# A change to a kernel

A Trainium2 kernel in Tile for eight cores. Each change is traced through the code before it is run; then its result is given, and at the end why.

## The inputs

From the reference program:

~~~python
kernel_name = 'mk_adaln_d1_jaxref_r8_998096'
~~~

The reference program's inputs, by name, type and shape, before any split over the cores:

~~~text
L0_attn_x: bfloat16 [1, 2048, 128]
L0_attn_Wq: bfloat16 [128, 128]
L0_attn_Wk: bfloat16 [128, 128]
L0_attn_Wv: bfloat16 [128, 128]
L0_attn_Wo: bfloat16 [128, 128]
L0_ffn_w_g: bfloat16 [128, 8]
L0_ffn_c_fc: bfloat16 [8, 128, 512]
L0_ffn_c_proj: bfloat16 [8, 512, 128]
L0_c: bfloat16 [1, 128]
L0_wmod: bfloat16 [128, 768]
~~~

## The kernel

This version passes the check below.

~~~python
import ml_dtypes
import numpy as np
from concourse import bass, mybir
F32, BF, F16, U32 = mybir.dt.float32, mybir.dt.bfloat16, mybir.dt.float16, mybir.dt.uint32
ACT = mybir.ActivationFunctionType
ALU = mybir.AluOpType
AX = mybir.AxisListType
G8 = [list(range(8))]
BIG = 3.0e38
def input_shard_spec():
    return {"L0_attn_x": (None, ("core_a", "core_b", "hbm"), None)}
def _tables():
    q = np.arange(128)
    ch, i = q // 16, q % 16
    const = np.zeros((128, 384), np.float16)
    const[q, (7 - ch) * 16 + i] = 1.0
    const[:, 128:256] = q[:, None] < q[None]
    const[:, 256:384] = 1.0
    c32 = np.zeros((128, 16), np.float32)
    c32[:, 0:4] = (q[:, None] // 8) % 4 == np.arange(4)[None]
    c32[:, 4:8] = (q[:, None] // 32) == np.arange(4)[None]
    c32[:, 8:16] = np.arange(8)[None]
    c1 = np.concatenate([np.eye(128, dtype=np.float16).view(np.uint16), c32.view(np.uint16)], axis=1)
    inv = 1.0 / 10000.0 ** (np.arange(0, 8, 2) / 8.0)
    freq = inv[(q % 8) // 2]
    tok = 8 * (q % 16) + q // 16
    core = np.zeros((8, 128, 536), np.uint16)
    for c in range(8):
        ang = freq[:, None] * (256 * c + np.concatenate([tok, 128 + tok]))[None]
        cs = np.stack([np.cos(ang).reshape(128, 2, 128), np.sin(ang).reshape(128, 2, 128)], axis=2)
        core[c, :, 0:512] = cs.reshape(128, 512).astype(np.float16).view(np.uint16)
        core[c, :, 512:520] = np.broadcast_to((np.arange(8) < c)[None], (128, 8)).astype(np.float16).view(np.uint16)
        cm = np.where(tok[:, None] <= 8 * np.arange(16)[None] + c, BIG, 0.0)
        core[c, :, 520:536] = cm.astype(ml_dtypes.bfloat16).view(np.uint16)
    return const, c1, core
def kernel(tc, ins, outs):
    nc = tc.nc
    E = mybir.EngineType
    with tc.manual_schedule(engines={E.PE, E.Activation, E.DVE, E.Pool, E.SP}):
        _body(tc, ins, outs)
def _body(tc, ins, outs):
    nc = tc.nc
    V, S, P, T = nc.vector, nc.scalar, nc.gpsimd, nc.tensor
    x, out = ins["L0_attn_x"], outs[0]
    t_const, t_c1, t_core = _tables()
    d_const = nc.inline_tensor(t_const, name="t_const")
    d_c1 = nc.inline_tensor(t_c1, name="t_c1")
    d_core = nc.inline_tensor(t_core, name="t_core")
    U16 = mybir.dt.uint16
    with tc.sbuf_pool(name="sb", bufs=1) as sb, tc.psum_pool(name="ps", bufs=2) as ps:
        S.preload_act_table_set("natural_log_exp_and_others")
        xt = sb.tile([128, 2, 128], BF, name="xt")
        for t in range(2):
            nc.sync.dma_start(out=xt[:, t, :], in_=x[0, 128 * t : 128 * t + 128, :].rearrange("(i s) f -> s i f", s=8))
        c1 = sb.tile([128, 160], U16, name="c1")
        S.dma_start(out=c1[:], in_=d_c1[:, :])
        cc_ = sb.tile([128, 1], BF, name="c_col")
        nc.sync.dma_start(out=cc_[:], in_=ins["L0_c"][:, :].rearrange("o k -> k o"))
        wmod = sb.tile([128, 768], BF, name="wmod")
        nc.sync.dma_start(out=wmod[:], in_=ins["L0_wmod"][:, :])
        wk = sb.tile([128, 128], BF, name="wk")
        wq = sb.tile([128, 128], BF, name="wq")
        wv = sb.tile([128, 128], BF, name="wv")
        wo = sb.tile([128, 128], BF, name="wo")
        wg = sb.tile([128, 8], BF, name="wg")
        const = sb.tile([128, 384], F16, name="const")
        cfc = sb.tile([128, 8, 512], BF, name="cfc")
        cpj = sb.tile([128, 8, 4, 128], BF, name="cpj")
        core = sb.tile([128, 536], U16, name="core")
        nc.sync.dma_start(out=wk[:], in_=ins["L0_attn_Wk"][:, :])
        pid = S.partition_id()
        S.dma_start(out=core[:], in_=d_core[bass.ds(pid, 1), :, :].rearrange("o p f -> (o p) f"))
        nc.sync.dma_start(out=wq[:], in_=ins["L0_attn_Wq"][:, :])
        nc.sync.dma_start(out=wv[:], in_=ins["L0_attn_Wv"][:, :])
        nc.sync.dma_start(out=const[:], in_=d_const[:, :])
        nc.sync.dma_start(out=wo[:], in_=ins["L0_attn_Wo"][:, :])
        nc.sync.dma_start(out=wg[:], in_=ins["L0_ffn_w_g"][:, :])
        ident = c1[:, 0:128].bitcast(F16)
        c32 = c1[:, 128:160].bitcast(F32)
        trig = core[:, 0:512].bitcast(F16).rearrange("p (b v k) -> p b v k", b=2, v=2)
        rmask = core[:, 512:520].bitcast(F16)
        cm = core[:, 520:536].bitcast(BF)
        rev, low, ones = const[:, 0:128], const[:, 128:256], const[:, 256:384]
        eps = sb.tile([128, 1], F32, name="eps")
        V.memset(eps[:], 1e-5)
        addc = sb.tile([128, 4], F32, name="addc")
        V.memset(addc[:, 0:2], 0.0)
        V.memset(addc[:, 2:4], 1.0)
        mh = sb.tile([128, 1], F32, name="mh")
        V.memset(mh[:], -0.5)
        vv = sb.tile([128, 2, 16, 9], F16, name="vv")
        V.memset(vv[:, :, :, 8:9], 1.0)
        st = sb.tile([128, 2, 6], F32, name="st")
        mv = sb.tile([128, 2, 2], F32, name="mv")
        rs = sb.tile([128, 2], F32, name="rs")
        for t in range(2):
            V.bn_stats(st[:, t, :], xt[:, t, :])
        for t in range(2):
            V.bn_aggr(mv[:, t, :], st[:, t, :])
        S.activation(rs[:], mv[:, :, 1], ACT.Ln, bias=eps[:])
        S.activation(rs[:], rs[:], ACT.Exp, scale=-0.5)
        e1 = sb.tile([128, 1], F32, name="e1")
        S.activation(e1[:], cc_[:], ACT.Exp, scale=-1.0)
        sc = sb.tile([128, 1], F16, name="sc")
        V.tensor_scalar(e1[:], e1[:], 1.0, None, ALU.add)
        V.reciprocal(e1[:], e1[:])
        V.tensor_tensor(sc[:], cc_[:], e1[:], ALU.mult)
        pm = ps.tile([128, 4], F32, name="pm", tag="m")
        for n, b in enumerate((0, 3, 1, 4)):
            T.matmul(pm[:, n : n + 1], lhsT=wmod[:, 128 * b : 128 * b + 128], rhs=sc[:], start=(n == 0), stop=(n == 3), skip_group_check=True)
        mc = sb.tile([128, 4], F32, name="mc")
        sa, sbb, ca1, cb1 = (mc[:, k : k + 1] for k in range(4))
        xn = [sb.tile([128, 128], F16, name=f"xn{t}") for t in range(2)]
        hT = [sb.tile([128, 128], F16, name=f"hT{t}") for t in range(2)]
        for t in range(2):
            V.tensor_scalar(xn[t][:], xt[:, t, :], mv[:, t, 0:1], rs[:, t : t + 1], ALU.subtract, ALU.mult)
        pt = [ps.tile([128, 128], F16, name=f"pt{t}", tag="acc") for t in range(2)]
        for t in range(2):
            T.transpose(pt[t][:], xn[t][:], ident)
        V.tensor_tensor(mc[:], pm[:], addc[:], ALU.add)
        V.tensor_scalar(hT[0][:], pt[0][:], ca1, sa, ALU.mult, ALU.add)
        S.activation(hT[1][:], pt[1][:], ACT.Identity, bias=sa, scale=ca1)
        def rotated(w, nm):
            r = sb.tile([128, 128], BF, name=nm)
            P.tensor_scalar(r[:, 0:128:2], w[:, 1:128:2], -1.0, None, ALU.mult)
            P.tensor_copy(r[:, 1:128:2], w[:, 0:128:2])
            return r
        wkr, wqr = rotated(wk, "wkr"), rotated(wq, "wqr")
        pk = ps.tile([128, 2, 2, 128], F32, name="pk", tag="s")
        pq = ps.tile([128, 2, 2, 128], F32, name="pq", tag="s")
        pk1 = ps.tile([128, 2, 128], F32, name="pk1", tag="m")
        T.matmul(pk[:, 0, 0, :], lhsT=wk[:], rhs=hT[0][:], start=True, stop=False, skip_group_check=True)
        T.matmul(pk[:, 0, 1, :], lhsT=wkr[:], rhs=hT[0][:], start=False, stop=True, skip_group_check=True)
        for b in range(2):
            T.matmul(pq[:, b, 0, :], lhsT=wq[:], rhs=hT[b][:], start=(b == 0), stop=False, skip_group_check=True)
            T.matmul(pq[:, b, 1, :], lhsT=wqr[:], rhs=hT[b][:], start=False, stop=(b == 1), skip_group_check=True)
        T.matmul(pk1[:, 0, :], lhsT=wk[:], rhs=hT[1][:], start=True, stop=False, skip_group_check=True)
        T.matmul(pk1[:, 1, :], lhsT=wkr[:], rhs=hT[1][:], start=False, stop=True, skip_group_check=True)
        pv = ps.tile([128, 2, 128], F32, name="pv", tag="acc")
        for t in range(2):
            T.matmul(pv[:, t, :], lhsT=hT[t][:], rhs=wv[:], start=(t == 0), stop=(t == 1), skip_group_check=True)
        px = ps.tile([128, 2, 128], F32, name="px", tag="acc")
        for t in range(2):
            T.matmul(px[:, t, :], lhsT=xt[:, t, :], rhs=ident, start=(t == 0), stop=(t == 1), skip_group_check=True)
        kT = [sb.tile([128, 128], F16, name=f"kT{b}") for b in range(2)]
        qT = sb.tile([128, 2, 128], F16, name="qT")
        tk = [sb.tile([128, 2, 128], F16, name=f"tk{b}") for b in range(2)]
        tq = sb.tile([128, 2, 2, 128], F16, name="tq")
        V.tensor_tensor(tk[0][:], pk[:, 0, :, :], trig[:, 0, :, :], ALU.mult)
        V.tensor_tensor(kT[0][:], tk[0][:, 0, :], tk[0][:, 1, :], ALU.add)
        V.tensor_tensor(tq[:], pq[:], trig, ALU.mult)
        V.tensor_tensor(qT[:], tq[:, :, 0, :], tq[:, :, 1, :], ALU.add)
        V.tensor_tensor(tk[1][:], pk1[:], trig[:, 1, :, :], ALU.mult)
        V.tensor_tensor(kT[1][:], tk[1][:, 0, :], tk[1][:, 1, :], ALU.add)
        S.activation(vv[:, :, :, 0:8], pv[:].rearrange("p t (h e) -> p t h e", e=8), ACT.Copy)
        xT = sb.tile([128, 256], BF, name="xT")
        S.activation(xT[:], px[:].rearrange("p t k -> p (t k)"), ACT.Copy)
        K = [sb.tile([128, 8, 128], F16, name=f"K{b}") for b in range(2)]
        Vg = sb.tile([128, 8, 288], F16, name="Vg")
        Qg = sb.tile([128, 16, 16], F16, name="Qg")
        xg = sb.tile([128, 16, 16], BF, name="xg")
        with tc.collective(replica_groups=G8, shared_outs=[K[0][:], K[1][:], Vg[:], Qg[:], xg[:]], sems=5) as cc:
            s0, s1, s2, s3, s4 = cc.sems
            a2a = dict(rearrange="R p (b S i) -> S p (R b) i", sizes={"b": 2, "S": 8, "i": 16})
            n0 = cc.remote_dma_broadcast_einops(K[0][:], kT[0][:], remote_sem=s0, repeat="R p f -> S p R f")
            n2 = cc.remote_dma_broadcast_einops(Qg[:], qT[:].rearrange("p b k -> p (b k)"), remote_sem=s2, **a2a)
            n1 = cc.remote_dma_broadcast_einops(K[1][:], kT[1][:], remote_sem=s1, repeat="R p f -> S p R f")
            n3 = cc.remote_dma_broadcast_einops(Vg[:], vv[:].rearrange("p t h e -> p (t h e)"), remote_sem=s3, repeat="R p f -> S p R f")
            n4 = cc.remote_dma_broadcast_einops(xg[:], xT[:], remote_sem=s4, **a2a)
            cc.wait_inc(s0, n0, acquire=[K[0][:]])
            cc.wait_inc(s2, n2, acquire=[Qg[:]])
            cc.wait_inc(s1, n1, acquire=[K[1][:]])
            cc.wait_inc(s3, n3, acquire=[Vg[:]])
            cc.wait_inc(s4, n4, acquire=[xg[:]])
        Vb = Vg[:].rearrange("p r (b h e) -> p (r b) h e", b=2, h=16)
        Q4 = sb.tile([128, 4, 2, 8, 16], F16, name="Q4")
        def q4(t):
            for m in range(4):
                V.tensor_scalar(Q4[:, m, t, :, :], Qg[:, (7, 15)[t] : (None, 7)[t] : -1, :], c32[:, m : m + 1], None, ALU.mult)
        K4 = {}
        def k4(J):
            K4[J] = sb.tile([128, 4, 128], F16, name="K4", tag="K4", bufs=4)
            for g in range(4):
                V.tensor_scalar(K4[J][:, g, :], K[J % 2][:, J // 2, :], c32[:, 4 + g : 5 + g], None, ALU.mult)
        scb = sb.tile([128, 128], F16, name="scb")
        prow = ps.tile([128, 256], F32, name="prow", tag="m")
        g1 = sb.tile([128, 256], F32, name="g1")
        g2 = sb.tile([128, 256], F32, name="g2")
        g3 = sb.tile([128, 256], F32, name="g3")
        grow = sb.tile([128, 128], F16, name="grow")
        wog = sb.tile([128, 128], F16, name="wog")
        cpg = sb.tile([128, 8, 4, 128], F16, name="cpg")
        P.tensor_copy(scb[:], sc[:].to_broadcast([128, 128]))
        T.matmul(prow[:, 0:128], lhsT=scb[:], rhs=wmod[:, 256:384], start=True, stop=False, skip_group_check=True)
        T.matmul(prow[:, 128:256], lhsT=scb[:], rhs=wmod[:, 640:768], start=False, stop=True, skip_group_check=True)
        def gates():
            V.tensor_copy(g3[:], prow[:])
            P.tensor_scalar(g1[:], g3[:], 0.25, None, ALU.max)
            P.tensor_scalar(g2[:], g3[:], -0.25, None, ALU.min)
            P.tensor_scalar(g3[:], g3[:], 0.0, None, ALU.is_ge)
            P.tensor_tensor(g1[:], g1[:], g2[:], ALU.subtract)
            P.tensor_tensor(g1[:], g1[:], g3[:], ALU.mult)
            P.tensor_tensor(g2[:], g1[:], g2[:], ALU.add)
            P.tensor_tensor(wog[:], wo[:], g2[:, 0:128], ALU.mult)
            P.tensor_copy(grow[:], g2[:, 128:256])
        def cpscale(e):
            V.tensor_tensor(cpg[:, e, :, :], cpj[:, e, :, :], grow[:].unsqueeze(1).to_broadcast([128, 4, 128]), ALU.mult)
        acc = [ps.tile([128, 16, 9], F32, name=f"acc{t}", tag="acc") for t in range(2)]
        order = [0, 2, 4, 6, 1, 3, 5, 7, 8, 10, 12, 14, 9, 11, 13, 15]
        units = []
        for J in order:
            for t in range(2):
                n = min((8 * (t + 1) - J) * 16, 128)
                if n > 0:
                    units += [(J, t, h, n) for h in range(16)]
        chunks, cur, used = [], [], 0
        for u in units:
            if used + u[3] > 1024:
                chunks.append(cur)
                cur, used = [], 0
            cur.append((u, used))
            used += u[3]
        chunks.append(cur)
        NCH = len(chunks)
        s_t, p_t = {}, {}
        started = [False, False]
        last = {t: max(i for i, w in enumerate(units) if w[1] == t) for t in range(2)}
        def scores(ci):
            s = s_t[ci] = ps.tile([128, 1024], F32, name="s", tag="s")
            segs = []
            for (J, t, h, n), o in chunks[ci]:
                a = 0
                while a < n:
                    b = min(n, a + 512 - (o + a) % 512)
                    segs.append([J, t, h, 1, a, b, o + a, n])
                    a = b
            runs = []
            for sg in segs:
                r = runs[-1] if runs else None
                if (r and r[0] == sg[0] and r[1] == sg[1] and r[2] // 4 == sg[2] // 4 and r[4] == 0 and sg[4] == 0
                        and r[5] == r[7] and sg[5] == sg[7] and r[6] // 512 == sg[6] // 512):
                    r[3] += 1
                else:
                    runs.append(list(sg))
            seen = set()
            for J, t, h, nh, a, b, o, n in runs:
                rhs = Q4[:, h % 4 : h % 4 + nh, t, :, :].rearrange("p m c i -> p m (c i)")[:, :, a:b]
                T.matmul(s[:, o : o + nh * (b - a)], lhsT=K4[J][:, h // 4, :], rhs=rhs, start=o // 512 not in seen, stop=True, skip_group_check=True)
                seen.add(o // 512)
        def exps(ci):
            w = chunks[ci][-1][1] + chunks[ci][-1][0][3]
            p = p_t[ci] = sb.tile([128, 1024], BF, name="p", tag="p", bufs=4)
            S.activation(p[:, 0:w], s_t[ci][:, 0:w], ACT.Exp, scale=float(8 ** -0.5))
            grp = {}
            for (J, t, h, n), o in chunks[ci]:
                if J // 8 == t:
                    grp.setdefault((J, t, n), []).append(o)
            for (J, t, n), os in grp.items():
                pp = p[:, os[0] : os[-1] + n].rearrange("p (h q) -> p h q", q=n)[:, :, n - 16 : n]
                V.tensor_tensor(pp, pp, cm.unsqueeze(1).to_broadcast([128, len(os), 16]), ALU.min)
        def pvs(ci):
            p = p_t.pop(ci)
            for (J, t, h, n), o in chunks[ci]:
                T.matmul(acc[t][0:n, h, :], lhsT=p[:, o : o + n], rhs=Vb[:, J, h, :],
                         start=not started[t], stop=((J, t, h, n) == units[last[t]]), skip_group_check=True)
                started[t] = True
        x1 = [sb.tile([128, 128], F32, name=f"x1_{t}") for t in range(2)]
        h2T = [sb.tile([128, 128], F16, name=f"h2T{t}") for t in range(2)]
        oh = sb.tile([128, 2, 2, 8], F16, name="oh")
        dv = sb.tile([128, 2], F32, name="dv")
        pr = sb.tile([128, 2, 2], F32, name="pr")
        def epilogue(t):
            rl = sb.tile([128, 16], F32, name=f"rl{t}")
            V.reciprocal(rl[:], acc[t][:, :, 8])
            on = sb.tile([128, 16, 8], F16, name=f"on{t}")
            V.tensor_tensor(on[:], acc[t][:, :, 0:8], rl[:].unsqueeze(2).to_broadcast([128, 16, 8]), ALU.mult)
            yield
            po = ps.tile([128, 128], F32, name=f"po{t}", tag="m")
            T.matmul(po[:], lhsT=on[:].rearrange("p h e -> p (h e)"), rhs=rev, start=True, stop=True)
            onT = sb.tile([128, 128], F16, name=f"onT{t}")
            V.tensor_copy(onT[:], po[:])
            yield
            px1 = ps.tile([128, 128], F32, name=f"px1{t}", tag="m")
            T.matmul(px1[:], lhsT=xg[:, 8 * t : 8 * t + 8, :].rearrange("p c i -> p (c i)"), rhs=ident, start=True, stop=False)
            T.matmul(px1[:], lhsT=onT[:], rhs=wog[:], start=False, stop=True)
            st2 = sb.tile([128, 6], F32, name=f"st2{t}")
            mv2 = sb.tile([128, 2], F32, name=f"mv2{t}")
            V.bn_stats(st2[:], px1[:])
            V.bn_aggr(mv2[:], st2[:])
            r2 = sb.tile([128, 1], F32, name=f"r2{t}")
            P.tensor_scalar(r2[:], mv2[:, 1:2], 1e-5, None, ALU.add)
            P.tensor_tensor(r2[:], r2[:], mh[:], ALU.pow)
            V.tensor_copy(x1[t][:], px1[:])
            yield
            xn2 = sb.tile([128, 128], F16, name=f"xn2{t}")
            V.tensor_scalar(xn2[:], x1[t][:], mv2[:, 0:1], r2[:], ALU.subtract, ALU.mult)
            yield
            ph = ps.tile([128, 128], F16, name=f"ph{t}", tag="m")
            T.transpose(ph[:], xn2[:], ident)
            V.tensor_scalar(h2T[t][:], ph[:], cb1, sbb, ALU.mult, ALU.add)
            yield
            pl = ps.tile([128, 8], F32, name=f"pl{t}", tag="m")
            T.matmul(pl[:], lhsT=h2T[t][:], rhs=wg[:], start=True, stop=True)
            lg = sb.tile([128, 8], F32, name=f"lg{t}")
            V.tensor_copy(lg[:], pl[:])
            mx = sb.tile([128, 8], F32, name=f"mx{t}")
            mi = sb.tile([128, 8], U32, name=f"mi{t}")
            mf = sb.tile([128, 2], F32, name=f"mf{t}")
            V.max(mx[:], lg[:])
            V.max_index(mi[:], mx[:], lg[:])
            V.tensor_copy(mf[:], mi[:, 0:2])
            for k in range(2):
                V.tensor_scalar(oh[:, t, k, :], c32[:, 8:16], mf[:, k : k + 1], None, ALU.is_equal)
            V.tensor_tensor(dv[:, t : t + 1], mx[:, 0:1], mx[:, 1:2], ALU.subtract)
        lastA = max(i for i, c in enumerate(chunks) if any(u[0][1] == 0 for u in c))
        need = {}
        for i, c in enumerate(chunks):
            for u in c:
                need.setdefault(u[0][0], i)
        q4(0)
        k4(0)
        q4(1)
        scores(0)
        k4(2)
        scores(1)
        done_k = {0, 2}
        epA = None
        for ci in range(NCH):
            exps(ci)
            for J in order:
                if J not in done_k and need[J] <= ci + 4:
                    k4(J)
                    done_k.add(J)
            if ci == 1:
                gates()
            if ci >= 10 and ci < 18:
                cpscale(ci - 10)
            if ci + 2 < NCH:
                scores(ci + 2)
            if ci >= 1:
                pvs(ci - 1)
            if ci == 3:
                S.dma_start(out=cpj[:], in_=ins["L0_ffn_c_proj"][:, :, :].rearrange("e (b f) d -> f e b d", f=128))
            if ci == 5:
                S.dma_start(out=cfc[:], in_=ins["L0_ffn_c_fc"][:, :, :].rearrange("e d f -> d e f"))
            if ci > lastA:
                if epA is None:
                    epA = epilogue(0)
                next(epA, None)
        for _ in epA:
            pass
        pvs(NCH - 1)
        f_t, g_t, y_t = {}, {}, {}
        def fc(t, e2):
            f = f_t[t, e2] = ps.tile([128, 2, 4, 128], F32, name="f", tag="s")
            for k in range(2):
                for b in range(4):
                    T.matmul(f[:, k, b, :], lhsT=cfc[:, 2 * e2 + k, 128 * b : 128 * b + 128], rhs=h2T[t][:], start=(b == 0), stop=(b == 3), skip_group_check=True)
        def gelu(t, e2):
            g = g_t[t, e2] = sb.tile([128, 2, 4, 128], BF, name="g", tag="g", bufs=4)
            S.activation(g[:], f_t[t, e2][:], ACT.Gelu)
        def proj(t, e2):
            if e2 % 2 == 0:
                y_t[t, e2 // 2] = ps.tile([128, 4, 128], F32, name="y", tag="acc")
            y, g = y_t[t, e2 // 2], g_t[t, e2]
            for k in range(2):
                for b in range(4):
                    T.matmul(y[:, 2 * (e2 % 2) + k, :], lhsT=g[:, k, b, :], rhs=cpg[:, 2 * e2 + k, b, :], start=(e2 % 2 == 0 and k == 0 and b == 0), stop=(b == 3), skip_group_check=True)
        ym = sb.tile([128, 2, 128], BF, name="ym")
        wt = {}
        def weigh(t, e2):
            for e in (2 * e2, 2 * e2 + 1):
                dst = ym[:, t, :] if e == 7 else x1[t][:]
                V.scalar_tensor_tensor(dst, y_t[t, e // 4][:, e % 4, :], wt[t][:, e : e + 1], x1[t][:], ALU.mult, ALU.add)
        epB = epilogue(1)
        next(epB)
        fc(0, 0)
        gelu(0, 0)
        next(epB)
        fc(0, 1)
        gelu(0, 1)
        for _ in epB:
            pass
        S.activation(dv[:], dv[:], ACT.Tanh, scale=0.5)
        V.tensor_scalar(pr[:, :, 0], dv[:], 0.5, 0.5, ALU.mult, ALU.add)
        V.tensor_scalar(pr[:, :, 1], dv[:], -0.5, 0.5, ALU.mult, ALU.add)
        og = sb.tile([128, 8, 32], F16, name="og")
        with tc.collective(replica_groups=G8, shared_outs=[og[:]], sems=1) as cc:
            (s1,) = cc.sems
            n1 = cc.remote_dma_broadcast_einops(og[:], oh[:].rearrange("p t k e -> p (t k e)"), remote_sem=s1, repeat="R p f -> S p R f")
            cc.wait_inc(s1, n1, acquire=[og[:]])
        fc(0, 2)
        gelu(0, 2)
        proj(0, 0)
        fc(0, 3)
        gelu(0, 3)
        proj(0, 1)
        tot = sb.tile([128, 2, 2, 8], F16, name="tot")
        ogm = sb.tile([128, 8, 32], F16, name="ogm")
        with nc.allow_low_precision("counts up to 8 are exact in float16"):
            V.tensor_reduce(tot[:].rearrange("p t k e -> p (t k e)"), og[:].rearrange("p r f -> p f r"), AX.X, ALU.add)
        V.tensor_tensor(ogm[:], og[:], rmask.unsqueeze(2).to_broadcast([128, 8, 32]), ALU.mult)
        fc(1, 0)
        gelu(1, 0)
        pkk = ps.tile([128, 2, 2, 8], F32, name="pkk", tag="m")
        pkf = pkk[:].rearrange("p t k e -> p (t k e)")
        T.matmul(pkf, lhsT=low, rhs=tot[:].rearrange("p t k e -> p (t k e)"), start=True, stop=False, skip_group_check=True)
        T.matmul(pkk[:, 1, :, :], lhsT=ones, rhs=tot[:, 0, :, :], start=False, stop=False, skip_group_check=True)
        for t in range(2):
            T.matmul(pkk[:, :, 1, :], lhsT=ones, rhs=tot[:, t : t + 1, 0, :].to_broadcast([128, 2, 8]), start=False, stop=False, skip_group_check=True)
        for r in range(8):
            T.matmul(pkf, lhsT=ident, rhs=ogm[:, r, :], start=False, stop=(r == 7), skip_group_check=True)
        kp = sb.tile([128, 2, 2, 8], F32, name="kp")
        V.scalar_tensor_tensor(kp[:], pkk[:], 639.5, oh[:], ALU.is_lt, ALU.mult)
        for t in range(2):
            w_ = wt[t] = sb.tile([128, 8], F32, name=f"w{t}")
            V.tensor_scalar(w_[:], kp[:, t, 0, :], pr[:, t, 0:1], None, ALU.mult)
            V.scalar_tensor_tensor(w_[:], kp[:, t, 1, :], pr[:, t, 1:2], w_[:], ALU.mult, ALU.add)
        proj(0, 2)
        weigh(0, 0)
        weigh(0, 1)
        fc(1, 1)
        gelu(1, 1)
        proj(0, 3)
        weigh(0, 2)
        weigh(0, 3)
        yg = [sb.tile([128, 8, 128], BF, name=f"yg{t}") for t in range(2)]
        ov = out[0, :, :].rearrange("(t p c) f -> t p c f", t=2, c=8)
        def finish(t):
            with tc.collective(replica_groups=G8, shared_outs=[yg[t][:]], sems=1) as cc:
                (s1,) = cc.sems
                n1 = cc.remote_dma_broadcast_einops(yg[t][:], ym[:, t, :], remote_sem=s1, repeat="R p f -> S p R f")
                cc.wait_inc(s1, n1, acquire=[yg[t][:]])
            nc.sync.dma_start(out=ov[t], in_=yg[t][:])
        finish(0)
        fc(1, 2)
        gelu(1, 2)
        proj(1, 0)
        weigh(1, 0)
        fc(1, 3)
        gelu(1, 3)
        proj(1, 1)
        weigh(1, 1)
        proj(1, 2)
        weigh(1, 2)
        proj(1, 3)
        weigh(1, 3)
        finish(1)
~~~

## The check

Each version is built for the chip and then run in the instruction-level simulator with its race detector on. The run must end, and the outputs must be finite and agree with the reference within bounds. A version can fail by a data race, a semaphore race, a deadlock, NaN or inf, wrong values, a read of memory that it has not written, or a refusal by the build. The simulator fills memory that was never written with NaN and refuses most reads of bytes that still belong to an earlier tile. Tile gives a tile its slot at its first write; tiles of one tag take their slots in the order in which the code first writes them, while other ready work may be reordered; a deadlock over slots is found when the kernel is built. The race detector takes semaphore waits and drains, with what follows from them, as order. Queue order serves between TensorE's matmuls and transposes, except in the row-tile case below; on another engine it does not order a compute instruction's write after an earlier compute instruction's read, whatever the distance. It also counts as data races, when nothing orders them, two engines on one PSUM bank and 32-partition quadrant, reads included; two matmuls from different row tiles of one tiling mode into one bank and quadrant; and two Pool instructions in which different Q7 cores both read or both write the same 16 partitions, the cores being counted from each operand's start partition. A wait on an engine's compute instruction covers its earlier compute instructions. Most reads of SBUF or PSUM bytes last written under another tensor's name are refused, padding included.

## Change 1, to the kernel above

~~~diff
--- before.py
+++ after.py
@@ -12,6 +12,7 @@
 def _tables():
     q = np.arange(128)
     ch, i = q // 16, q % 16
+    tok = 8 * i + ch
     const = np.zeros((128, 384), np.float16)
     const[q, (7 - ch) * 16 + i] = 1.0
     const[:, 128:256] = q[:, None] < q[None]
@@ -20,10 +21,11 @@
     c32[:, 0:4] = (q[:, None] // 8) % 4 == np.arange(4)[None]
     c32[:, 4:8] = (q[:, None] // 32) == np.arange(4)[None]
     c32[:, 8:16] = np.arange(8)[None]
-    c1 = np.concatenate([np.eye(128, dtype=np.float16).view(np.uint16), c32.view(np.uint16)], axis=1)
+    perm = np.zeros((128, 128), np.float16)
+    perm[tok, q] = 1.0
+    c1 = np.concatenate([perm.view(np.uint16), c32.view(np.uint16), np.eye(128, dtype=np.float16).view(np.uint16)], axis=1)
     inv = 1.0 / 10000.0 ** (np.arange(0, 8, 2) / 8.0)
     freq = inv[(q % 8) // 2]
-    tok = 8 * (q % 16) + q // 16
     core = np.zeros((8, 128, 536), np.uint16)
     for c in range(8):
         ang = freq[:, None] * (256 * c + np.concatenate([tok, 128 + tok]))[None]
@@ -50,9 +52,8 @@
     with tc.sbuf_pool(name="sb", bufs=1) as sb, tc.psum_pool(name="ps", bufs=2) as ps:
         S.preload_act_table_set("natural_log_exp_and_others")
         xt = sb.tile([128, 2, 128], BF, name="xt")
-        for t in range(2):
-            nc.sync.dma_start(out=xt[:, t, :], in_=x[0, 128 * t : 128 * t + 128, :].rearrange("(i s) f -> s i f", s=8))
-        c1 = sb.tile([128, 160], U16, name="c1")
+        nc.sync.dma_start(out=xt[:], in_=x[0, :, :].rearrange("(t p) f -> p t f", p=128))
+        c1 = sb.tile([128, 288], U16, name="c1")
         S.dma_start(out=c1[:], in_=d_c1[:, :])
         cc_ = sb.tile([128, 1], BF, name="c_col")
         nc.sync.dma_start(out=cc_[:], in_=ins["L0_c"][:, :].rearrange("o k -> k o"))
@@ -75,7 +76,8 @@
         nc.sync.dma_start(out=const[:], in_=d_const[:, :])
         nc.sync.dma_start(out=wo[:], in_=ins["L0_attn_Wo"][:, :])
         nc.sync.dma_start(out=wg[:], in_=ins["L0_ffn_w_g"][:, :])
-        ident = c1[:, 0:128].bitcast(F16)
+        perm = c1[:, 0:128].bitcast(F16)
+        ident = c1[:, 160:288].bitcast(F16)
         c32 = c1[:, 128:160].bitcast(F32)
         trig = core[:, 0:512].bitcast(F16).rearrange("p (b v k) -> p b v k", b=2, v=2)
         rmask = core[:, 512:520].bitcast(F16)
@@ -90,6 +92,13 @@
         V.memset(mh[:], -0.5)
         vv = sb.tile([128, 2, 16, 9], F16, name="vv")
         V.memset(vv[:, :, :, 8:9], 1.0)
+        wz = sb.tile([128, 512], F16, name="wz")
+        V.memset(wz[:], 0.0)
+        pw = ps.tile([128, 1024], F32, name="pw", tag="s")
+        def warm(n):
+            for k in range(n):
+                T.matmul(pw[:, 0:512], lhsT=wz[:, 0:128], rhs=wz[:], start=True, stop=True)
+        warm(9)
         st = sb.tile([128, 2, 6], F32, name="st")
         mv = sb.tile([128, 2, 2], F32, name="mv")
         rs = sb.tile([128, 2], F32, name="rs")
@@ -97,10 +106,10 @@
             V.bn_stats(st[:, t, :], xt[:, t, :])
         for t in range(2):
             V.bn_aggr(mv[:, t, :], st[:, t, :])
+        e1 = sb.tile([128, 1], F32, name="e1")
+        S.activation(e1[:], cc_[:], ACT.Exp, scale=-1.0)
         S.activation(rs[:], mv[:, :, 1], ACT.Ln, bias=eps[:])
         S.activation(rs[:], rs[:], ACT.Exp, scale=-0.5)
-        e1 = sb.tile([128, 1], F32, name="e1")
-        S.activation(e1[:], cc_[:], ACT.Exp, scale=-1.0)
         sc = sb.tile([128, 1], F16, name="sc")
         V.tensor_scalar(e1[:], e1[:], 1.0, None, ALU.add)
         V.reciprocal(e1[:], e1[:])
@@ -114,9 +123,9 @@
         hT = [sb.tile([128, 128], F16, name=f"hT{t}") for t in range(2)]
         for t in range(2):
             V.tensor_scalar(xn[t][:], xt[:, t, :], mv[:, t, 0:1], rs[:, t : t + 1], ALU.subtract, ALU.mult)
-        pt = [ps.tile([128, 128], F16, name=f"pt{t}", tag="acc") for t in range(2)]
-        for t in range(2):
-            T.transpose(pt[t][:], xn[t][:], ident)
+        pt = [ps.tile([128, 128], F32, name=f"pt{t}", tag="acc") for t in range(2)]
+        for t in range(2):
+            T.matmul(pt[t][:], lhsT=xn[t][:], rhs=perm, start=True, stop=True)
         V.tensor_tensor(mc[:], pm[:], addc[:], ALU.add)
         V.tensor_scalar(hT[0][:], pt[0][:], ca1, sa, ALU.mult, ALU.add)
         S.activation(hT[1][:], pt[1][:], ACT.Identity, bias=sa, scale=ca1)
@@ -125,6 +134,10 @@
             P.tensor_scalar(r[:, 0:128:2], w[:, 1:128:2], -1.0, None, ALU.mult)
             P.tensor_copy(r[:, 1:128:2], w[:, 0:128:2])
             return r
+        mm = sb.tile([128, 4, 128], F16, name="mm")
+        gm = sb.tile([128, 4, 128], F16, name="gm")
+        P.tensor_copy(mm[:], c32[:, 0:4].unsqueeze(2).to_broadcast([128, 4, 128]))
+        P.tensor_copy(gm[:], c32[:, 4:8].unsqueeze(2).to_broadcast([128, 4, 128]))
         wkr, wqr = rotated(wk, "wkr"), rotated(wq, "wqr")
         pk = ps.tile([128, 2, 2, 128], F32, name="pk", tag="s")
         pq = ps.tile([128, 2, 2, 128], F32, name="pq", tag="s")
@@ -141,7 +154,7 @@
             T.matmul(pv[:, t, :], lhsT=hT[t][:], rhs=wv[:], start=(t == 0), stop=(t == 1), skip_group_check=True)
         px = ps.tile([128, 2, 128], F32, name="px", tag="acc")
         for t in range(2):
-            T.matmul(px[:, t, :], lhsT=xt[:, t, :], rhs=ident, start=(t == 0), stop=(t == 1), skip_group_check=True)
+            T.matmul(px[:, t, :], lhsT=xt[:, t, :], rhs=perm, start=(t == 0), stop=(t == 1), skip_group_check=True)
         kT = [sb.tile([128, 128], F16, name=f"kT{b}") for b in range(2)]
         qT = sb.tile([128, 2, 128], F16, name="qT")
         tk = [sb.tile([128, 2, 128], F16, name=f"tk{b}") for b in range(2)]
@@ -175,13 +188,12 @@
         Vb = Vg[:].rearrange("p r (b h e) -> p (r b) h e", b=2, h=16)
         Q4 = sb.tile([128, 4, 2, 8, 16], F16, name="Q4")
         def q4(t):
-            for m in range(4):
-                V.tensor_scalar(Q4[:, m, t, :, :], Qg[:, (7, 15)[t] : (None, 7)[t] : -1, :], c32[:, m : m + 1], None, ALU.mult)
+            qs = Qg[:, (7, 15)[t] : (None, 7)[t] : -1, :].unsqueeze(1).to_broadcast([128, 4, 8, 16])
+            V.tensor_tensor(Q4[:, :, t, :, :], qs, mm[:].rearrange("p m (c i) -> p m c i", c=8), ALU.mult)
         K4 = {}
         def k4(J):
             K4[J] = sb.tile([128, 4, 128], F16, name="K4", tag="K4", bufs=4)
-            for g in range(4):
-                V.tensor_scalar(K4[J][:, g, :], K[J % 2][:, J // 2, :], c32[:, 4 + g : 5 + g], None, ALU.mult)
+            V.tensor_tensor(K4[J][:], K[J % 2][:, J // 2, :].unsqueeze(1).to_broadcast([128, 4, 128]), gm[:], ALU.mult)
         scb = sb.tile([128, 128], F16, name="scb")
         prow = ps.tile([128, 256], F32, name="prow", tag="m")
         g1 = sb.tile([128, 256], F32, name="g1")
@@ -206,7 +218,7 @@
         def cpscale(e):
             V.tensor_tensor(cpg[:, e, :, :], cpj[:, e, :, :], grow[:].unsqueeze(1).to_broadcast([128, 4, 128]), ALU.mult)
         acc = [ps.tile([128, 16, 9], F32, name=f"acc{t}", tag="acc") for t in range(2)]
-        order = [0, 2, 4, 6, 1, 3, 5, 7, 8, 10, 12, 14, 9, 11, 13, 15]
+        order = [0, 6, 4, 2, 7, 5, 3, 1, 14, 12, 10, 15, 13, 11, 9, 8]
         units = []
         for J in order:
             for t in range(2):
@@ -288,8 +300,7 @@
             V.bn_stats(st2[:], px1[:])
             V.bn_aggr(mv2[:], st2[:])
             r2 = sb.tile([128, 1], F32, name=f"r2{t}")
-            P.tensor_scalar(r2[:], mv2[:, 1:2], 1e-5, None, ALU.add)
-            P.tensor_tensor(r2[:], r2[:], mh[:], ALU.pow)
+            P.scalar_tensor_tensor(r2[:], mv2[:, 1:2], 1e-5, mh[:], ALU.add, ALU.pow)
             V.tensor_copy(x1[t][:], px1[:])
             yield
             xn2 = sb.tile([128, 128], F16, name=f"xn2{t}")
@@ -317,13 +328,12 @@
         for i, c in enumerate(chunks):
             for u in c:
                 need.setdefault(u[0][0], i)
+        k4(0)
         q4(0)
-        k4(0)
+        scores(0)
         q4(1)
-        scores(0)
-        k4(2)
         scores(1)
-        done_k = {0, 2}
+        done_k = {0}
         epA = None
         for ci in range(NCH):
             exps(ci)
@@ -368,32 +378,42 @@
                     T.matmul(y[:, 2 * (e2 % 2) + k, :], lhsT=g[:, k, b, :], rhs=cpg[:, 2 * e2 + k, b, :], start=(e2 % 2 == 0 and k == 0 and b == 0), stop=(b == 3), skip_group_check=True)
         ym = sb.tile([128, 2, 128], BF, name="ym")
         wt = {}
+        xo = [sb.tile([128, 128], F32, name=f"xo{t}") for t in range(2)]
         def weigh(t, e2):
             for e in (2 * e2, 2 * e2 + 1):
-                dst = ym[:, t, :] if e == 7 else x1[t][:]
-                V.scalar_tensor_tensor(dst, y_t[t, e // 4][:, e % 4, :], wt[t][:, e : e + 1], x1[t][:], ALU.mult, ALU.add)
+                ye, we = y_t[t, e // 4][:, e % 4, :], wt[t][:, e : e + 1]
+                if e == 1:
+                    V.tensor_scalar(xo[t][:], ye, we, None, ALU.mult)
+                else:
+                    a = (x1, xo)[e % 2][t]
+                    V.scalar_tensor_tensor(a[:], ye, we, a[:], ALU.mult, ALU.add)
+            if e2 == 3:
+                V.tensor_tensor(ym[:, t, :], x1[t][:], xo[t][:], ALU.add)
         epB = epilogue(1)
         next(epB)
         fc(0, 0)
         gelu(0, 0)
-        next(epB)
         fc(0, 1)
         gelu(0, 1)
+        next(epB)
+        next(epB)
+        next(epB)
+        fc(0, 2)
+        gelu(0, 2)
+        next(epB)
+        proj(0, 0)
         for _ in epB:
             pass
-        S.activation(dv[:], dv[:], ACT.Tanh, scale=0.5)
-        V.tensor_scalar(pr[:, :, 0], dv[:], 0.5, 0.5, ALU.mult, ALU.add)
-        V.tensor_scalar(pr[:, :, 1], dv[:], -0.5, 0.5, ALU.mult, ALU.add)
         og = sb.tile([128, 8, 32], F16, name="og")
         with tc.collective(replica_groups=G8, shared_outs=[og[:]], sems=1) as cc:
             (s1,) = cc.sems
             n1 = cc.remote_dma_broadcast_einops(og[:], oh[:].rearrange("p t k e -> p (t k e)"), remote_sem=s1, repeat="R p f -> S p R f")
             cc.wait_inc(s1, n1, acquire=[og[:]])
-        fc(0, 2)
-        gelu(0, 2)
-        proj(0, 0)
         fc(0, 3)
         gelu(0, 3)
+        S.activation(dv[:], dv[:], ACT.Tanh, scale=0.5)
+        V.tensor_scalar(pr[:, :, 0], dv[:], 0.5, 0.5, ALU.mult, ALU.add)
+        V.tensor_scalar(pr[:, :, 1], dv[:], -0.5, 0.5, ALU.mult, ALU.add)
         proj(0, 1)
         tot = sb.tile([128, 2, 2, 8], F16, name="tot")
         ogm = sb.tile([128, 8, 32], F16, name="ogm")
~~~

### Trace

1. Hunks in order.
 - `_tables`: `tok` moves up; `perm` is new; c1 becomes perm | c32 | eye, 288 columns.
 - x comes in one DMA in natural token order.
 - `perm` and `ident` are views of c1.
 - `wz`, `pw` (tag "s") and `warm(9)` are added.
 - `e1` Exp moves ahead of Ln.
 - `pt` becomes F32, written by matmul with `perm`; `px` uses `perm`.
 - Pool fills `mm` and `gm`; `q4` and `k4` become single Vector `tensor_tensor` ops.
 - `order` is new, with a new prologue and `done_k`.
 - `r2` becomes one Pool `scalar_tensor_tensor`.
 - `weigh` splits into `x1` and `xo`.
 - The tail order of `epB`, `fc`, `gelu`, `proj` and Tanh changes.

2. Permutation. Before, row q = s*16+i of `xt` held token 8i+s, which is `tok[q]`. Now row p holds token p, and `perm[tok, q] = 1.0` gives `pt[f,q]` = sum over p of xn[p,f]·perm[p,q] = xn[tok[q],f]. For q=17, ch=1 and i=1, so token 9, as before. `px` follows the same rule, and trig and cm still use `tok`. The statistics are per row and stay with their rows.

3. c1 offsets. c32 is 16 F32, or 32 U16, at 128:160; byte 256 is a multiple of 4. The eye starts at 160. Later users of `ident` (`ph`, `px1`, `pkf`) want the true identity and get it. `xg` holds permuted tokens as before, so `px1` is unchanged. The tile and the table both have 288 columns.

4. `pt` in F32 takes 512 B of a 2 KiB bank. `hT[0]` reads one PSUM tensor with SBUF scalars, which is legal.

5. `pw` is 4 KiB, two banks of tag "s"; two slots make 4 banks, plus 2 for "m" and 2 for "acc": 8. Does `pw` starve anyone? `pk` takes the other slot and `pq` takes `pw`'s after nine matmuls, all on TensorE, where the Trainium skill's PSUM page says writes land in issue order. `wz` is fully memset, and `pw` is never read.

6. `mm` and `gm`: Pool reads SBUF c1 and writes SBUF, both starting at partition 0, so each Q7 core stays in its own partitions. Does `qs` fit? Its free dims are (0,4), (-16,8), (1,16): three. The Trainium skill lists `s3s3d3_tt` as three 3-D patterns, with partitions counted apart, so it fits. The output `Q4[:, :, t]` merges to (256,4),(1,128). Values are products with 0/1 and exact. `k4` has two free dims. The reads of `mm` and `gm` cross engines, and Tile gives the semaphores.

7. Chunks with the new `order`, packed by `used + u[3] > 1024`. J=0: chunks 0–3. J=6 starts in 4, J=4 in 6, J=2 in 9, J=7 in 13, J=5 in 15, J=3 in 18, J=1 in 21 and ends in 25. J=14: 25. J=12: 26. J=10: 27–28. J=15: 28. J=13: 28–29. J=11: 29–30. J=9: 30–32. J=8: 32–34. NCH=35. The last t=0 unit is in 23, so `lastA` = 23.

8. Is a K4 always built before use? `need[J] <= ci + 4` builds J=6 at ci=0, and `scores(4)` comes at ci=2. `scores(1)` needs only J=0, t=0, and Q4 half 1 is first needed in chunk 2. The prologue is sound.

9. Does K4 with `bufs=4` deadlock? The fifth tile waits for the one four places back.
 - k4(7) comes at ci=9 and waits for J=0, last scored in chunk 3.
 - k4(15) and k4(13) come at ci=24 and wait for J=1 and J=14, last in 25; `scores(25)` was issued at ci=23.
 - k4(11) at 25 waits for J=12, chunk 26, issued at ci=24.
 - k4(9) at 26 waits for J=10, last in chunk 28, whose `scores(28)` is written after it in the same iteration.
 - k4(8) at 28 waits for J=15, chunk 28, already issued.

10. Does k4(9) close a cycle? Vector stalls there. `scores(28)` on TensorE needs K4 of 10, 15 and 13, built by ci=24, and an "s" slot from chunk 26, freed by the Scalar Exp of `exps(26)`. That Exp needs the p slot of chunk 22, freed by `pvs(22)` at ci=23. Earlier TensorE work is `pvs(24)`, whose masks were issued at ci=24, and the epilogue's `po` at ci=25, whose `on` was issued at ci=24. None of it sits behind k4(9) on Vector. It is a stall and no cycle.

11. `acc`. The first units of both t have J=0 and n=128, so `start` clears all four quadrants and later heads overwrite clear columns. J=0 covers every head on 128 partitions before the n<128 units, so those add. The final unit is J=1 for t=0 and J=8 for t=1; `epilogue(0)` begins at ci=24, after `pvs(23)`. A mask slice such as J=13 in chunk 28 covers four contiguous 48-wide heads, and `grp` is per chunk.

12. `r2` = (var + 1e-5) pow -0.5, operands all [128,1] in SBUF; Pool touches no PSUM. The two operators were already used on Pool. Whether Pool takes the fused form the Trainium skill does not say; some risk remains.

13. `weigh`: e=0 adds into `x1`, e=1 first writes `xo`, odd e add to `xo`, even to `x1`, and e=7 precedes the sum into `ym`. Each op has one PSUM tensor. `xo` is written before it is read.

14. Tail. `epilogue` has five yields; the calls are 1, then 3, then 1, then the rest, so all runs. `f(0,2)` reuses `f(0,0)`'s slot after `gelu(0,0)`. `y[0,0]` takes acc0's slot, read in epilogue 0; `y[0,1]` takes acc1's; `y[1,0]` follows `weigh(0,1)`. The g slot of (0,0) is freed by `proj(0,0)` before `gelu(1,0)`. `oh` is full before its collective, and `dv` is full before Tanh; `pr` is written before `wt`.

15. Moving `e1` ahead only reorders independent Scalar work; Exp and Ln share the preloaded set. SBUF growth is a few KiB.

16. No fault was found. The riskiest new access is k4(9) into J=10's slot, closed by `scores(28)` depending only on tiles already built and on `exps(26)`. What is left is builder acceptance of the fused Pool op and of the stall. The forecast is a pass.

Verdict before the run: it passes the check (chance of passing: 77 in 100).

### Result

The version was refused by the build.

~~~text
ValueError: I-830: Engine Pool is invalid for TensorScalarPtr instruction. Must be DVE. A scalar_tensor_tensor runs only on the Vector engine (DVE), and the compiler refuses the program. Use nc.vector.scalar_tensor_tensor
~~~

## Trying a fix

Step 12 left open whether Pool takes the fused form, and the message answers it: the new line `P.scalar_tensor_tensor(r2[:], mv2[:, 1:2], 1e-5, mh[:], ALU.add, ALU.pow)` is the refused instruction, which only Vector runs. Pool gets back its two separate ops, already built there with `ALU.add` and `ALU.pow`.

~~~diff
--- before.py
+++ after.py
@@ -301,5 +301,6 @@
             V.bn_aggr(mv2[:], st2[:])
             r2 = sb.tile([128, 1], F32, name=f"r2{t}")
-            P.scalar_tensor_tensor(r2[:], mv2[:, 1:2], 1e-5, mh[:], ALU.add, ALU.pow)
+            P.tensor_scalar(r2[:], mv2[:, 1:2], 1e-5, None, ALU.add)
+            P.tensor_tensor(r2[:], r2[:], mh[:], ALU.pow)
             V.tensor_copy(x1[t][:], px1[:])
             yield
~~~

The two Pool lines are those of the passing kernel, on [128, 1] operands in SBUF from partition 0, and no other `scalar_tensor_tensor` is on Pool. They add no tile and no space. The refusal came while the program was being built, so the K4 slots with `bufs=4`, the new `order` and the moved tail have not been tested; a slot deadlock or a race there is the remaining risk. Chance of passing: 77 in 100.

The patched version passed the check.

The pass confirms that the fused line was the fault and that no second one hid behind the refusal in the check, though the patched version was not run on a chip. The patch cures the fault for the check. It gives up only the fusion of `r2` and keeps the rest of the change. No run tested the Vector form that the message offers.

## Why change 1 failed

The deciding rule comes from the message: the compiler takes the instruction form by engine, so the operators, shapes and memories do not matter. Before the change the same value came from `P.tensor_scalar` and `P.tensor_tensor`, two forms that Pool accepts. Splitting the line leaves the arithmetic unchanged. The `scalar_tensor_tensor` calls in `weigh` and for `kp` and `w_` were already issued on `V`.

On a chip. The build refuses this version, so no program exists and nothing reaches a chip.

The trace in hindsight. Step 12 reached the right line and named the right doubt, but step 16 still forecast a pass. The legality of the two operators in separate instructions was taken as support for a third instruction form.

The printed code offered a hint: every other `scalar_tensor_tensor` is issued on `V`, and the compute calls on Pool elsewhere are only `tensor_scalar`, `tensor_tensor` and `tensor_copy`. That is an absence and no rule, but it left this pair of engine and form without precedent. It was a greater risk than the K4 slot that step 16 chose.

Step 12's operand facts stand. Step 10's finding of no cycle agrees with the patched version, which changes only the lines for `r2` and passed. One detail of step 10 is off: chunk 24 holds only J=1 with t=1, which fails `J // 8 == t`, so `pvs(24)` has no masks to wait for. The conclusion is unaffected. In step 13, "Each op has one PSUM tensor" is off for the last op: the sum into `ym` reads only `x1` and `xo`, both in SBUF, and stays legal.

To carry over. When a change issues a `scalar_tensor_tensor`, check its engine: the compiler takes it only on the Vector engine, even where Pool accepts both operators in separate instructions.
